# A change to a kernel

A Trainium2 kernel in raw Bass. Each change is traced through the code before it is run; then its result is given, and at the end why.

## The inputs

From the reference program:

~~~python
kernel_name = 'mk_xattn_ffn_d1_seqx_r8_8a0d96'
~~~

The reference program's inputs, by name, type and shape:

~~~text
x: float32 [16, 64, 256]
ctx_2048: float32 [16, 64, 256]
L0_xattn_gamma: float32 []
L0_ffn_w_gate: float32 [1024, 256]
L0_ffn_w_up: float32 [1024, 256]
L0_ffn_w_down: float32 [256, 1024]
L0_ffn_ln_weight: float32 [1024]
~~~

## The kernel

This version passes the check below.

~~~python
from contextlib import ExitStack
import concourse.bass as bass
from concourse import mybir
ALU = mybir.AluOpType
ACT = mybir.ActivationFunctionType
AX = mybir.AxisListType
F32 = mybir.dt.float32
BF16 = mybir.dt.bfloat16
P = 128
B, D, L = 16, 64, 256
HEADS = 8
DH = D // HEADS
ROWS = B * D
T = ROWS // P
BH = P // DH
HALF = BH // 2
HID = 1024
PARTS = 3
REP = DH * PARTS
STACK = REP * PARTS
STACK_M = STACK + PARTS
A_BANKS = 3
MBUF = 4
QT, LT, KC = L // P, L // P, L // P
IC = HID // P
NBUF = 3
LAG = 14
RING = 8
GROUP = 4
SCALE = float(DH) ** -0.5
EPS = 1e-5
RMS_EPS = 1e-6
QP = 127.0
ROUND = 12582912.0
N_W = float(HID * L)
DMA = 16
PE_CTX, PE_M, PE_OTR, PE_RET, PE_ATR = 15, 21, 64, 70, 82
PE_G0, PE_G1, PE_HTR0, PE_HTR1, PE_DOWN = 86, 88, 105, 108, 113
ACT_QK1, ACT_QK2, ACT_CTX, ACT_M, ACT_O, ACT_AQ, ACT_AT = -31, -25, 16, 20, 62, 79, 82
ACT_T0, ACT_T1, ACT_SQ, ACT_HQ, ACT_H0, ACT_H1 = 86, 87, 93, 101, 107, 108
DVE_DEN, DVE_NORM, DVE_X1, DVE_LN, DVE_AGGR, DVE_XN, DVE_AMAX = 64, 66, 69, 69, 70, 73, 73
DVE_GU0, DVE_H0, DVE_GU1, DVE_H1, DVE_HMAX, DVE_OUT = 88, 88, 89, 90, 95, 113
POOL_XHAT, POOL_QK1, POOL_QK3, POOL_M, POOL_RSTD = -29, -26, -19, 21, 71
POOL_A, POOL_HW0, POOL_HW1, POOL_CR, POOL_H = 77, 97, 100, 100, 101
SP_STORE, SP_LOAD, SP_OUT = -26, -20, 119
SP_W = (12, 13, 14, 21, 22, 23, 24, 25, 26, 27, 28, 29)
SP_LNW = 50
ACT_WS, WS_STEP, PE_W, DVE_W, POOL_WQ, DVE_WQ, WQ_STEP = 28, 5, 41, 41, 42, 44, 4
PE_WB, WB_STEP, WB_LAG = 45, 2, 0
POOL_INIT, DVE_STATS = 10, 8
BANK_CTX, BANK_M, BANK_OTR, BANK_RET, BANK_ATR, BANK_HTR0, BANK_HTR1, BANK_DOWN, BANK_W = 1, 1, 0, 0, 1, 0, 1, 0, 0
FIRST = -BH
PV_LAG = 2
PERIOD = 2 * BH
LAST = (PERIOD * (T - 1) + SP_OUT) // 2 + 2
N = BH * T
def tile_at(m, r):
    u, rest = divmod(m - r, PERIOD)
    return u if rest == 0 and 0 <= u < T else None
def half_at(m, r):
    k, rest = divmod(m - r, PERIOD // 2)
    return k if rest == 0 and 0 <= k < 2 * T else None
def unit(n):
    t, i = divmod(n, BH)
    return t, i, HALF * (i // HALF) + 2 * (i % GROUP) + (i % HALF) // GROUP
def build(nc, x, ctx_in, gamma, w_gate, w_up, w_down, ln_weight, out):
    q_scratch = nc.dram_tensor("q_scratch", (T, DH, PARTS, BH, L), BF16, kind="Internal").ap()
    k_scratch = nc.dram_tensor("k_scratch", (T, DH, PARTS, BH, L), BF16, kind="Internal").ap()
    x_rows = x.rearrange("(g b) d l -> g (b d) l", g=T)
    ctx_rows = ctx_in.rearrange("(g b) d l -> g (b d) l", g=T)
    out_rows = out.rearrange("(g b) d l -> g (b d) l", g=T)
    with ExitStack() as ctx:
        def sb(name, shape, dt=F32):
            return ctx.enter_context(nc.sbuf_tensor(name, shape, dt))
        def ps(name):
            return ctx.enter_context(nc.psum_tensor(name, [P, 512], F32))
        def sem(name):
            return ctx.enter_context(nc.semaphore(name))
        x_sb = sb("x_sb", [P, T, L])
        c_sb = sb("c_sb", [P, T, L])
        w_sb = sb("w_sb", [P, 3, HID * L // P])
        lnw = sb("lnw", [P, HID])
        gam = sb("gam", [P, 1])
        ident = sb("ident", [P, P])
        ident_b = sb("ident_b", [P, P], BF16)
        ones = sb("ones", [P, P])
        neg_half = sb("neg_half", [P, T])
        minus_one = sb("minus_one", [P, 1])
        stats = sb("stats", [P, T, 6])
        mv = sb("mv", [P, T, 2])
        rstd = sb("rstd", [P, T])
        shift = sb("shift", [P, T - 1])
        xhat = sb("xhat", [P, 2, L])
        rest = sb("rest", [P, 2, L])
        q_parts = sb("q_parts", [P, 2, PARTS, L], BF16)
        k_parts = sb("k_parts", [P, 2, PARTS, L], BF16)
        q_stack = sb("q_stack", [STACK_M, NBUF, BH, L], BF16)
        k_stack = sb("k_stack", [STACK_M, NBUF, BH, L], BF16)
        one_rows = sb("one_rows", [PARTS, L], BF16)
        mneg = sb("mneg", [P, MBUF, HALF * QT])
        mrest = sb("mrest", [P, HALF * QT])
        m_parts = sb("m_parts", [P, 2, PARTS, HALF * QT], BF16)
        mt = sb("mt", [PARTS * HALF * QT, 2, P], BF16)
        probs = sb("probs", [P, RING, LT * L])
        vt = sb("vt", [P, 2, LT, BH // 2, 2, 4 * DH])
        o_sb = sb("o_sb", [P, 2 * L])
        rden = sb("rden", [P, 2, QT, HALF])
        on = sb("on", [P, QT, 2, HALF, DH])
        x1 = sb("x1", [P, 2, L])
        stats2 = sb("stats2", [P, 6])
        mv2 = sb("mv2", [P, 2])
        rstd2 = sb("rstd2", [P, 1])
        xn = sb("xn", [P, L])
        aq = sb("aq", [P, L])
        aT = sb("aT", [P, KC, P], BF16)
        a_max = sb("a_max", [P, 1])
        a_inv = sb("a_inv", [P, 1])
        a_sig = sb("a_sig", [P, 1])
        wsum = sb("wsum", [P, 3])
        wmean = sb("wmean", [P, 3])
        winv = sb("winv", [P, 3])
        whalf = sb("whalf", [P, 1])
        tscale = sb("tscale", [P, 1])
        hscale = sb("hscale", [P, 1])
        hscale2 = sb("hscale2", [P, 1])
        hscale127 = sb("hscale127", [P, 1])
        th = sb("th", [P, 2, 512])
        gu = sb("gu", [P, 2, 512])
        h = sb("h", [P, HID])
        unused = sb("unused", [P, HID * L // P])
        hw = sb("hw", [P, HID])
        hq = sb("hq", [P, HID])
        hT = sb("hT", [P, IC, P], BF16)
        ssq = sb("ssq", [P, 2])
        hvar = sb("hvar", [P, 1])
        hrms = sb("hrms", [P, 1])
        cr = sb("cr", [P, 1])
        cr127 = sb("cr127", [P, 1])
        h_max = sb("h_max", [P, 1])
        h_inv = sb("h_inv", [P, 1])
        h_rec = sb("h_rec", [P, 1])
        h_sig = sb("h_sig", [P, 1])
        yscale = sb("yscale", [P, 1])
        y_sb = sb("y_sb", [P, 2, L])
        wgT = sb("wgT", [P, 2, KC, HID], BF16)
        wdT = sb("wdT", [P, IC, L], BF16)
        psA = [ps(f"psA{i}") for i in range(A_BANKS)]
        psB = [ps("psB0"), ps("psB1")]
        psO = ps("psO")
        psG = ps("psG")
        psU = ps("psU")
        banks = (psG, psU)
        s_x = [sem(f"x_loaded{i}") for i in range(3)]
        s_c = [sem(f"ctx_loaded{i}") for i in range(3)]
        s_w = [sem(f"w_loaded{i}") for i in range(3)]
        s_lnw = sem("lnw_loaded")
        s_rows = sem("rows_of_ones_made")
        s_ident = sem("ident_made")
        s_const = sem("const_made")
        s_vt0 = sem("vt_cleared")
        s_xvar = sem("x_variance")
        s_rstd = sem("x_rstd")
        s_xhat = sem("xhat_made")
        s_p1 = sem("first_part")
        s_r1 = sem("first_rest")
        s_p2 = sem("second_part")
        s_p3 = sem("third_part")
        s_qst = [sem(f"q_stored{i}") for i in range(2)]
        s_kst = [[sem(f"k_part{c}_stored{i}") for i in range(2)] for c in range(PARTS)]
        s_ones = [sem(f"ones_loaded{i}") for i in range(NBUF)]
        s_stack = [sem(f"stack_loaded{i}") for i in range(NBUF)]
        s_a = sem("a_scores")
        s_red = sem("row_max")
        s_ms = sem("max_split")
        s_mt = sem("max_transposed")
        s_mtsb = sem("max_rows_copied")
        s_mrow = [sem(f"max_rows_loaded{i}") for i in range(2)]
        s_b = sem("b_scores")
        s_exp = sem("exps")
        s_pv = sem("outputs_summed")
        s_ctr = sem("ctx_transposed")
        s_vt = sem("vt_ready")
        s_oev = sem("o_copied")
        s_otr = sem("o_transposed")
        s_den = sem("sums_inverted")
        s_on = sem("o_normalised")
        s_ret = sem("ret_transposed")
        s_x1 = sem("x1_made")
        s_stat2 = sem("x1_statistics")
        s_var2 = sem("x1_variance")
        s_rstd2 = sem("x1_rstd")
        s_xn = sem("x1_normalised")
        s_amax = sem("a_max_done")
        s_asig = sem("a_scale")
        s_aq = sem("a_rounded")
        s_atr = sem("a_transposed")
        s_aT = sem("aT_ready")
        s_tsc = sem("tanh_scale")
        s_g = sem("gate_done")
        s_u = sem("up_done")
        s_th = sem("tanh_done")
        s_gu = sem("gate_used")
        s_h = sem("h_done")
        s_ssq = sem("sum_of_squares")
        s_hw = sem("h_weighted")
        s_cr = sem("rms_scale")
        s_hmax = sem("h_max_done")
        s_hsig = sem("h_scale")
        s_ysc = sem("y_scale")
        s_hq = sem("h_rounded")
        s_htr = sem("h_transposed")
        s_hT = sem("hT_ready")
        s_hq_last = sem("h_rounded_dve")
        s_hT_last = sem("hT_ready_dve")
        s_y = sem("down_done")
        s_out = sem("out_made")
        s_st = [sem("out_stored0"), sem("out_stored1")]
        s_ws = sem("w_abs_sums")
        s_wt = sem("w_totals")
        s_wm = sem("w_means")
        s_wr = sem("w_rounded")
        s_wq = sem("w_limited")
        s_wtr = sem("w_transposed")
        s_wT = sem("wT_act")
        s_wTd = sem("wT_dve")
        s_dve = sem("dve_chain")
        s_pool = sem("pool_chain")
        block = ctx.enter_context(nc.Block())
        def gate_up(u, c):
            return (psA[0], psA[1]) if (u, c) == (T - 1, 1) else (psG, psU)
        WB = {PE_WB + WB_STEP * k: k for k in range(12)}
        def store(eng, t, k, c):
            src, dst, done = ((k_parts, k_scratch, s_kst[c]), (q_parts, q_scratch, s_qst))[k]
            eng.dma_start(dst[t, :, c].rearrange("d b l -> b d l"), src[:, t % 2, c, :]).then_inc(done[t % 2], DMA)
        def first_rest(eng, t, k):
            eng.wait_ge(s_p1, 2 * t + k + 1)
            eng.tensor_tensor(rest[:, k, :], (c_sb[:, t, :], xhat[:, t % 2, :])[k], (k_parts, q_parts)[k][:, t % 2, 0, :],
                              ALU.subtract).then_inc(s_r1, 1)
        def third_part(eng, t, k):
            if t >= 2:
                eng.wait_ge((s_kst[2], s_qst)[k][t % 2], (DMA, PARTS * DMA)[k] * (t // 2))
            eng.wait_ge(s_p2, 2 * t + k + 1)
            part = (k_parts, q_parts)[k]
            eng.tensor_tensor(part[:, t % 2, 2, :], rest[:, k, :], part[:, t % 2, 1, :], ALU.subtract).then_inc(s_p3, 1)
        def weigh(eng, u, c):
            eng.wait_ge(s_h, 2 * u + c + 1)
            if u:
                eng.wait_ge(s_hq, u)
            else:
                eng.wait_ge(s_lnw, 2 * DMA)
            half = slice(c * 512, (c + 1) * 512)
            eng.tensor_tensor(hw[:, half], h[:, half], lnw[:, half], ALU.mult).then_inc(s_hw, 1)
        def load_k(eng, t):
            for c in range(PARTS):
                eng.wait_ge(s_kst[c][t % 2], DMA * (t // 2 + 1))
                row = k_scratch[t, :, c].rearrange("d b l -> d (b l)")
                eng.dma_start(k_stack[REP * c:REP * (c + 1), t % NBUF].rearrange("p b l -> p (b l)"),
                              row.unsqueeze(1).to_broadcast([DH, PARTS, BH * L])).then_inc(s_stack[t % NBUF], DMA)
        def load_q(eng, t):
            eng.wait_ge(s_qst[t % 2], PARTS * DMA * (t // 2 + 1))
            rows = q_scratch[t].rearrange("d c b l -> (d c) (b l)")
            for c in range(PARTS):
                eng.dma_start(q_stack[REP * c:REP * (c + 1), t % NBUF].rearrange("p b l -> p (b l)"),
                              rows).then_inc(s_stack[t % NBUF], DMA)
        def load_ones(eng, t):
            eng.dma_start(k_stack[STACK:STACK_M, t],
                          one_rows[:, :].unsqueeze(1).to_broadcast([PARTS, BH, L])).then_inc(s_ones[t], DMA)
        @block.sync
        def _(sp):
            def load_w(k, j):
                wide = w_sb[:, k, :].rearrange("p (c n) -> p c n", c=4)
                if k < 2:
                    rows = (w_gate, w_up)[k].rearrange("(j c p) n -> j p c n", c=2, p=P)[j]
                    sp.dma_start(wide[:, j, :].rearrange("p (c n) -> p c n", c=2), rows).then_inc(s_w[k], DMA)
                else:
                    half = slice(512 * (j % 2), 512 * (j % 2 + 1))
                    sp.dma_start(wide[:, j, :], w_down[P * (j // 2):P * (j // 2 + 1), half]).then_inc(s_w[k], DMA)
            for t in range(2):
                sp.dma_start(c_sb[:, t, :], ctx_rows[t]).then_inc(s_c[t], DMA)
                sp.dma_start(x_sb[:, t, :], x_rows[t]).then_inc(s_x[t], DMA)
            for c in range(PARTS):
                sp.wait_ge((s_p1, s_p2, s_p3)[c], 2)
                store(sp, 0, 1, c)
            load_q(sp, 0)
            sp.wait_ge(s_rows, 1)
            load_ones(sp, 0)
            for m in range(2 * FIRST, 2 * LAST):
                t = tile_at(m, SP_STORE)
                if t:
                    for c in range(PARTS):
                        for k in range(2):
                            sp.wait_ge((s_p1, s_p2, s_p3)[c], 2 * t + k + 1)
                            store(sp, t, k, c)
                t = tile_at(m, SP_LOAD)
                if t:
                    if t >= NBUF:
                        sp.wait_ge(s_b, BH * (t - NBUF + 1))
                    load_k(sp, t)
                    load_q(sp, t)
                    if t < NBUF:
                        load_ones(sp, t)
                if m in SP_W:
                    load_w(*divmod(SP_W.index(m), 4))
                if m == SP_LNW:
                    sp.dma_start(lnw[:, :], ln_weight.partition_broadcast(P)).then_inc(s_lnw, DMA)
                    sp.dma_start(gam[:, :], gamma.partition_broadcast(P)).then_inc(s_lnw, DMA)
                k = half_at(m, ACT_M)
                if k is not None:
                    t, half = divmod(k, 2)
                    sp.wait_ge(s_mtsb, k + 1)
                    sp.dma_start(q_stack[STACK:STACK_M, t % NBUF, half * HALF:(half + 1) * HALF, :]
                                 .rearrange("c b (q l) -> c (b q) l", q=QT), mt[:, k % 2, :]).then_inc(s_mrow[half], DMA)
                u = tile_at(m, SP_OUT)
                if u is not None:
                    sp.wait_ge(s_out, u + 1)
                    sp.dma_start(out_rows[u], y_sb[:, u % 2, :]).then_inc(s_st[u % 2], DMA)
            for i in range(2):
                sp.wait_ge(s_st[i], DMA * (T // 2))
        @block.tensor
        def _(pe):
            read = {}
            def take(bank, reader, count):
                if bank in read:
                    pe.wait_ge(*read[bank])
                read[bank] = (reader, count)
            def keep_clock(count):
                for _ in range(count):
                    pe.matmul(psB[0][:, :], aT[:, 0, :], wgT[:, 0, 0, 0:512], start=True, stop=True)
            pe.wait_ge(s_ident, 2)
            for m in range(2 * FIRST, 2 * LAST):
                n, after = divmod(m, 2)
                if not after and 0 <= n < N:
                    t, i, bh = unit(n)
                    if i == 0:
                        pe.wait_ge(s_stack[t % NBUF], 2 * PARTS * DMA * (t // NBUF + 1))
                    if n >= A_BANKS:
                        pe.wait_ge(s_red, n - A_BANKS + 1)
                    for qt in range(QT):
                        mm = pe.matmul(psA[n % A_BANKS][:, qt * L:(qt + 1) * L],
                                       q_stack[0:STACK, t % NBUF, bh, qt * P:(qt + 1) * P],
                                       k_stack[0:STACK, t % NBUF, bh, :], start=True, stop=True)
                    mm.then_inc(s_a, 1)
                b = n - LAG
                if after and 0 <= b < N:
                    t, i, bh = unit(b)
                    if i % HALF == 0:
                        pe.wait_ge(s_mrow[i // HALF], DMA * (t + 1))
                    if b < NBUF * BH and i == 0:
                        pe.wait_ge(s_ones[t], DMA)
                    if b >= 2:
                        pe.wait_ge(s_exp, b - 1)
                    for lt in range(LT):
                        mm = pe.matmul(psB[b % 2][:, lt * L:(lt + 1) * L],
                                       k_stack[:, t % NBUF, bh, lt * P:(lt + 1) * P],
                                       q_stack[:, t % NBUF, bh, :], start=True, stop=True)
                    mm.then_inc(s_b, 1)
                g = (n - LAG - PV_LAG) // GROUP
                if after and (n - LAG - PV_LAG) % GROUP == GROUP - 1 and 0 <= g < N // GROUP:
                    t, i = divmod(g, BH // GROUP)
                    half, par = divmod(i, 2)
                    pe.wait_ge(s_exp, GROUP * (g + 1))
                    if i == 0:
                        pe.wait_ge(s_vt, 2 * (t + 1))
                        if t:
                            pe.wait_ge(s_oev, t)
                    for lt in range(LT):
                        for j in range(GROUP):
                            mm = pe.matmul(psO[32 * j:32 * (j + 1), half * L:(half + 1) * L],
                                           vt[:, t % 2, lt, half * GROUP + j, par, :],
                                           probs[:, (GROUP * g + j) % RING, lt * L:(lt + 1) * L],
                                           start=(par == 0 and lt == 0), stop=(par == 1 and lt == LT - 1))
                    mm.then_inc(s_pv, 1)
                t = tile_at(m, PE_CTX)
                if t is not None:
                    take(BANK_CTX, s_vt, 2 * (t + 1))
                    pe.wait_ge(s_c[min(t, 2)], DMA)
                    for lt in range(LT):
                        mm = pe.transpose(banks[BANK_CTX][:, lt * P:(lt + 1) * P], c_sb[:, t, lt * P:(lt + 1) * P], ident[:, :])
                    mm.then_inc(s_ctr, 1)
                k = half_at(m, PE_M)
                if k is not None:
                    take(BANK_M, s_mtsb, k + 1)
                    pe.wait_ge(s_ms, k + 1)
                    pe.transpose(banks[BANK_M][0:PARTS * HALF * QT, 0:P // 2].bitcast(BF16),
                                 m_parts[:, k % 2].rearrange("p c n -> p (c n)"), ident_b[:, :]).then_inc(s_mt, 1)
                if m == PE_W:
                    take(BANK_W, s_wm, 1)
                    pe.wait_ge(s_ws, 3)
                    pe.matmul(banks[BANK_W][:, 0:3], ones[:, :], wsum[:, :], start=True, stop=True).then_inc(s_wt, 1)
                if m in WB:
                    k = WB[m]
                    bank = banks[k % 2]
                    take(k % 2, (s_wT, s_wTd)[k % 2], k // 2 + 1)
                    w, r = divmod(k, 4)
                    pe.wait_ge(s_wq, w + 1)
                    for j in range(4):
                        if w < 2:
                            cc, kc = divmod(r, 2)
                            src = w_sb[:, w, (4 * cc + j) * L + kc * P:(4 * cc + j) * L + (kc + 1) * P]
                        else:
                            ic, hc = 2 * r + j // 2, j % 2
                            src = w_sb[:, w, hc * HID + ic * P:hc * HID + (ic + 1) * P]
                        mm = pe.transpose(bank[:, j * P:(j + 1) * P], src, ident[:, :])
                    mm.then_inc(s_wtr, 1)
                u = tile_at(m, PE_OTR)
                if u is not None:
                    take(BANK_OTR, s_on, 2 * (u + 1))
                    pe.wait_ge(s_oev, u + 1)
                    for k in range(4):
                        mm = pe.transpose(banks[BANK_OTR][:, k * P:(k + 1) * P], o_sb[:, k * P:(k + 1) * P], ident[:, :])
                    mm.then_inc(s_otr, 1)
                u = tile_at(m, PE_RET)
                if u is not None:
                    take(BANK_RET, s_x1, u + 1)
                    pe.wait_ge(s_on, 2 * (u + 1))
                    for qt in range(QT):
                        mm = pe.transpose(banks[BANK_RET][:, qt * P:(qt + 1) * P],
                                          on[:, qt].rearrange("p a b d -> p (a b d)"), ident[:, :])
                    mm.then_inc(s_ret, 1)
                u = tile_at(m, PE_ATR)
                if u is not None:
                    take(BANK_ATR, s_aT, u + 1)
                    pe.wait_ge(s_aq, u + 1)
                    for kc in range(KC):
                        mm = pe.transpose(banks[BANK_ATR][:, kc * P:(kc + 1) * P], aq[:, kc * P:(kc + 1) * P], ident[:, :])
                    mm.then_inc(s_atr, 1)
                for c, r in ((0, PE_G0), (1, PE_G1)):
                    u = tile_at(m, r)
                    if u is not None:
                        if c == 0:
                            pe.wait_ge(s_aT, u + 1)
                            pe.wait_ge(s_wT, 6)
                            pe.wait_ge(s_wTd, 6)
                        if (u, c) == (T - 1, 1):
                            pe.wait_ge(s_red, N)
                        for w, bank, done, reader in ((0, gate_up(u, c)[0], s_g, s_gu), (1, gate_up(u, c)[1], s_u, s_h)):
                            if (u, c) != (T - 1, 1):
                                take(w, reader, 2 * u + c + 1)
                            for kc in range(KC):
                                mm = pe.matmul(bank[:, :], aT[:, kc, :], wgT[:, w, kc, c * 512:(c + 1) * 512],
                                               start=(kc == 0), stop=(kc == KC - 1))
                            mm.then_inc(done, 1)
                        if (u, c) == (T - 1, 1):
                            keep_clock(4)
                            pe.wait_ge(s_h, 2 * T - 1)
                            keep_clock(4)
                            pe.wait_ge(s_h, 2 * T)
                            keep_clock(6)
                            pe.wait_ge(s_hmax, T)
                            keep_clock(2)
                for c, r in ((0, PE_HTR0), (1, PE_HTR1)):
                    u = tile_at(m, r)
                    if u is not None:
                        last = (u, c) == (T - 1, 0)
                        pe.wait_ge(*((s_hq, u + 1) if not last else (s_hq_last, 1)))
                        bank = banks[(BANK_HTR0, BANK_HTR1)[c]]
                        take((BANK_HTR0, BANK_HTR1)[c], *((s_hT, min(2 * u + c + 1, 2 * T - 1)) if not last else (s_hT_last, 1)))
                        for j in range(4):
                            ic = 4 * c + j
                            mm = pe.transpose(bank[:, j * P:(j + 1) * P], hq[:, ic * P:(ic + 1) * P], ident[:, :])
                        mm.then_inc(s_htr, 1)
                u = tile_at(m, PE_DOWN)
                if u is not None:
                    take(BANK_DOWN, s_out, u + 1)
                    for ic in range(IC):
                        if ic == 0 and u == T - 1:
                            pe.wait_ge(s_hT_last, 1)
                        elif ic % (IC // 2) == 0:
                            pe.wait_ge(s_hT, min(2 * u + ic // 4 + 1, 2 * T - 1))
                        mm = pe.matmul(banks[BANK_DOWN][:, 0:L], hT[:, ic, :], wdT[:, ic, :], start=(ic == 0), stop=(ic == IC - 1))
                    mm.then_inc(s_y, 1)
        @block.scalar
        def _(act):
            act.wait_ge(s_c[0], DMA)
            act.activation(k_parts[:, 0, 0, :], c_sb[:, 0, :], ACT.Copy).then_inc(s_p1, 1)
            act.wait_ge(s_p1, 1)
            store(act, 0, 0, 0)
            act.wait_ge(s_r1, 1)
            act.activation(k_parts[:, 0, 1, :], rest[:, 0, :], ACT.Copy).then_inc(s_p2, 1)
            act.wait_ge(s_p2, 1)
            store(act, 0, 0, 1)
            act.wait_ge(s_xhat, 1)
            act.activation(q_parts[:, 0, 0, :], xhat[:, 0, :], ACT.Copy).then_inc(s_p1, 1)
            act.wait_ge(s_p3, 1)
            store(act, 0, 0, 2)
            act.wait_ge(s_r1, 2)
            act.activation(q_parts[:, 0, 1, :], rest[:, 1, :], ACT.Copy).then_inc(s_p2, 1)
            act.wait_ge(s_p3, 2)
            load_k(act, 0)
            act.dma_start(x_sb[:, 2:T, :], x_rows[2:T].rearrange("g p l -> p g l")).then_inc(s_x[2], DMA)
            act.dma_start(c_sb[:, 2:T, :], ctx_rows[2:T].rearrange("g p l -> p g l")).then_inc(s_c[2], DMA)
            for m in range(2 * FIRST, 2 * LAST):
                n, after = divmod(m, 2)
                b = n - LAG
                if after and 0 <= b < N:
                    act.wait_ge(s_b, b + 1)
                    if b >= RING:
                        act.wait_ge(s_pv, (b - RING) // GROUP + 1)
                    act.activation(probs[:, b % RING, :], psB[b % 2][:, :], ACT.Exp, scale=SCALE).then_inc(s_exp, 1)
                t = tile_at(m, ACT_QK1)
                if t:
                    if t >= 2:
                        act.wait_ge(s_kst[0][t % 2], DMA * (t // 2))
                        act.wait_ge(s_qst[t % 2], PARTS * DMA * (t // 2))
                    act.wait_ge(s_c[min(t, 2)], DMA)
                    act.activation(k_parts[:, t % 2, 0, :], c_sb[:, t, :], ACT.Copy).then_inc(s_p1, 1)
                    act.wait_ge(s_xhat, t + 1)
                    act.activation(q_parts[:, t % 2, 0, :], xhat[:, t % 2, :], ACT.Copy).then_inc(s_p1, 1)
                t = tile_at(m, ACT_QK2)
                if t:
                    if t >= 2:
                        act.wait_ge(s_kst[1][t % 2], DMA * (t // 2))
                    for k in range(2):
                        act.wait_ge(s_r1, 2 * t + k + 1)
                        act.activation((k_parts, q_parts)[k][:, t % 2, 1, :], rest[:, k, :], ACT.Copy).then_inc(s_p2, 1)
                k, off = divmod(m - ACT_WS, WS_STEP)
                if off == 0 and 0 <= k < 3:
                    act.wait_ge(s_w[k], 4 * DMA)
                    act.activation(unused[:, :], w_sb[:, k, :], ACT.Abs,
                                   accum_out=wsum[:, k:k + 1]).then_inc(s_ws, 1)
                    act.wait_ge(s_ws, k + 1)
                k = half_at(m, ACT_M)
                if k is not None:
                    act.wait_ge(s_mt, k + 1)
                    if k >= 2:
                        act.wait_ge(s_mrow[k % 2], DMA * (k // 2))
                    act.activation(mt[:, k % 2, :], banks[BANK_M][0:PARTS * HALF * QT, 0:P // 2].bitcast(BF16),
                                   ACT.Copy).then_inc(s_mtsb, 1)
                u = tile_at(m, ACT_O)
                if u is not None:
                    act.wait_ge(s_pv, (BH // GROUP) * (u + 1))
                    if u:
                        act.wait_ge(s_otr, u)
                    act.activation(o_sb[:, :], psO[:, :], ACT.Copy).then_inc(s_oev, 1)
                if m - WB_LAG in WB and WB[m - WB_LAG] % 2 == 0:
                    k = WB[m - WB_LAG]
                    act.wait_ge(s_wtr, k + 1)
                    w, r = divmod(k, 4)
                    cc, kc = divmod(r, 2)
                    dst = wgT[:, w, kc, 512 * cc:512 * (cc + 1)] if w < 2 else wdT[:, 2 * r:2 * r + 2, :].rearrange("p a b -> p (a b)")
                    act.activation(dst, psG[:, :], ACT.Identity, bias=-ROUND).then_inc(s_wT, 1)
                u = tile_at(m, ACT_AQ)
                if u is not None:
                    act.wait_ge(s_asig, u + 1)
                    if u:
                        act.wait_ge(s_atr, u)
                    act.activation(aq[:, :], xn[:, :], ACT.Identity, bias=ROUND, scale=a_sig[:, 0:1]).then_inc(s_aq, 1)
                u = tile_at(m, ACT_AT)
                if u is not None:
                    act.wait_ge(s_atr, u + 1)
                    if u:
                        act.wait_ge(s_u, 2 * u)
                    act.activation(aT[:, :, :].rearrange("p a b -> p (a b)"), banks[BANK_ATR][:, 0:KC * P], ACT.Identity,
                                   bias=-ROUND).then_inc(s_aT, 1)
                for c, r in ((0, ACT_T0), (1, ACT_T1)):
                    u = tile_at(m, r)
                    if u is not None:
                        act.wait_ge(s_g, 2 * u + c + 1)
                        act.wait_ge(s_tsc, u + 1)
                        if u:
                            act.wait_ge(s_gu, 2 * u + c - 1)
                        act.activation(th[:, c, :], gate_up(u, c)[0][:, :], ACT.Tanh, scale=tscale[:, 0:1]).then_inc(s_th, 1)
                u = tile_at(m, ACT_SQ)
                if u is not None:
                    if u:
                        act.wait_ge(s_cr, u)
                    if u < T - 1:
                        act.wait_ge(s_h, 2 * u + 2)
                        act.activation(unused[:, 0:HID], h[:, :], ACT.Square, accum_out=ssq[:, 0:1]).then_inc(s_ssq, 1)
                    else:
                        for c in range(2):
                            act.wait_ge(s_h, 2 * u + c + 1)
                            act.activation(unused[:, c * 512:(c + 1) * 512], h[:, c * 512:(c + 1) * 512], ACT.Square,
                                           accum_out=ssq[:, c:c + 1]).then_inc(s_ssq, 1)
                u = tile_at(m, ACT_HQ)
                if u is not None:
                    act.wait_ge(s_hsig, u + 1)
                    if u:
                        act.wait_ge(s_htr, 2 * u)
                    first = 0 if u < T - 1 else HID // 2
                    act.activation(hq[:, first:HID], hw[:, first:HID], ACT.Identity, bias=ROUND,
                                   scale=h_sig[:, 0:1]).then_inc(s_hq, 1)
                for c, r, bank in ((0, ACT_H0, banks[BANK_HTR0]), (1, ACT_H1, banks[BANK_HTR1])):
                    u = tile_at(m, r)
                    if u is not None and (u, c) != (T - 1, 0):
                        act.wait_ge(s_htr, 2 * u + c + 1)
                        if u:
                            act.wait_ge(s_y, u)
                        act.activation(hT[:, 4 * c:4 * c + 4, :].rearrange("p a b -> p (a b)"), bank[:, :],
                                       ACT.Identity, bias=-ROUND).then_inc(s_hT, 1)
                t = tile_at(m, ACT_CTX)
                if t is not None:
                    act.wait_ge(s_ctr, t + 1)
                    act.wait_ge(s_vt0, 4)
                    if t >= 2:
                        act.wait_ge(s_pv, (BH // GROUP) * (t - 1))
                    src = banks[BANK_CTX][:, 0:LT * P].rearrange("p (a b i d) -> p a b i d", a=LT, i=2, d=DH)
                    for i in range(2):
                        act.activation(vt[:, t % 2, :, :, i, 2 * DH * i:2 * DH * i + DH], src[:, :, :, i, :],
                                       ACT.Copy).then_inc(s_vt, 1)
        @block.vector
        def _(dve):
            links = [0]
            def link(ins):
                links[0] += 1
                ins.then_inc(s_dve, 1)
                dve.wait_ge(s_dve, links[0])
            dve.wait_ge(s_x[0], DMA)
            link(dve.bn_stats(stats[:, 0, :], x_sb[:, 0, :]))
            dve.bn_aggr(mv[:, 0, :], stats[:, 0, :]).then_inc(s_xvar, 1)
            first_rest(dve, 0, 0)
            dve.wait_ge(s_rstd, 1)
            dve.tensor_scalar(xhat[:, 0, :], x_sb[:, 0, :], mv[:, 0, 0:1], rstd[:, 0:1],
                              ALU.subtract, ALU.mult).then_inc(s_xhat, 1)
            third_part(dve, 0, 0)
            dve.wait_ge(s_xhat, 1)
            first_rest(dve, 0, 1)
            third_part(dve, 0, 1)
            for m in range(2 * FIRST, 2 * LAST):
                n, after = divmod(m, 2)
                if m in (2 * FIRST, DVE_STATS):
                    tiles = range(1, 2) if m == 2 * FIRST else range(2, T)
                    dve.wait_ge(s_x[tiles[0]], DMA)
                    for t in tiles:
                        st = dve.bn_stats(stats[:, t, :], x_sb[:, t, :])
                    link(st)
                    for t in tiles:
                        st = dve.bn_aggr(mv[:, t, :], stats[:, t, :])
                    st.then_inc(s_xvar, 1)
                if after and 0 <= n < N:
                    k = n // HALF
                    if n % HALF == 0 and k >= MBUF:
                        dve.wait_ge(s_ms, k - MBUF + 1)
                    bh = unit(n)[2]
                    dve.wait_ge(s_a, n + 1)
                    dve.tensor_reduce(mneg[:, k % MBUF, QT * (bh % HALF):QT * (bh % HALF + 1)],
                                      psA[n % A_BANKS][:, :].rearrange("p (q l) -> p q l", q=QT), AX.X, ALU.max,
                                      negate=True).then_inc(s_red, 1)
                if m == DVE_W:
                    dve.wait_ge(s_wt, 1)
                    link(dve.tensor_scalar(wmean[:, :], banks[BANK_W][:, 0:3], 1.0 / N_W, EPS, ALU.mult, ALU.max))
                    link(dve.reciprocal(winv[:, :], wmean[:, :]))
                    dve.tensor_scalar(whalf[:, :], wmean[:, 0:1], 0.5, None, ALU.mult).then_inc(s_wm, 1)
                k, off = divmod(m - DVE_WQ, WQ_STEP)
                if off == 0 and 0 <= k < 3:
                    dve.wait_ge(s_wr, k + 1)
                    dve.tensor_scalar(w_sb[:, k, :], w_sb[:, k, :], ROUND - 1.0, ROUND + 1.0, ALU.max,
                                      ALU.min).then_inc(s_wq, 1)
                if m - WB_LAG in WB and WB[m - WB_LAG] % 2 == 1:
                    k = WB[m - WB_LAG]
                    w, r = divmod(k, 4)
                    cc, kc = divmod(r, 2)
                    dst = wgT[:, w, kc, 512 * cc:512 * (cc + 1)] if w < 2 else wdT[:, 2 * r:2 * r + 2, :].rearrange("p a b -> p (a b)")
                    dve.wait_ge(s_wtr, k + 1)
                    dve.tensor_scalar(dst, psU[:, :], ROUND, None, ALU.subtract).then_inc(s_wTd, 1)
                u = tile_at(m, DVE_DEN)
                if u is not None:
                    dve.wait_ge(s_otr, u + 1)
                    o = banks[BANK_OTR][:, :].rearrange("p (a q b d) -> p a q b d", a=2, q=QT, d=2 * DH)
                    if u:
                        dve.wait_ge(s_on, 2 * u)
                    dve.reciprocal(rden[:, :, :, :], o[:, :, :, :, DH]).then_inc(s_den, 1)
                u = tile_at(m, DVE_NORM)
                if u is not None:
                    dve.wait_ge(s_den, u + 1)
                    if u:
                        dve.wait_ge(s_ret, u)
                    o = banks[BANK_OTR][:, :].rearrange("p (a q b d) -> p a q b d", a=2, q=QT, d=2 * DH)
                    for a in range(2):
                        dve.tensor_tensor(on[:, :, a], o[:, a, :, :, 0:DH],
                                          rden[:, a].unsqueeze(3).to_broadcast([P, QT, HALF, DH]),
                                          ALU.mult).then_inc(s_on, 1)
                u = tile_at(m, DVE_X1)
                if u is not None:
                    dve.wait_ge(s_ret, u + 1)
                    if u == 0:
                        dve.wait_ge(s_lnw, 2 * DMA)
                    dve.scalar_tensor_tensor(out=x1[:, u % 2, :], in0=banks[BANK_RET][:, 0:L], scalar=gam[:, 0:1],
                                             in1=x_sb[:, u, :], op0=ALU.mult, op1=ALU.add).then_inc(s_x1, 1)
                u = tile_at(m, DVE_LN)
                if u is not None:
                    dve.wait_ge(s_x1, u + 1)
                    if u:
                        dve.wait_ge(s_var2, u)
                    dve.bn_stats(stats2[:, :], x1[:, u % 2, :]).then_inc(s_stat2, 1)
                u = tile_at(m, DVE_AGGR)
                if u is not None:
                    dve.wait_ge(s_stat2, u + 1)
                    if u:
                        dve.wait_ge(s_xn, u)
                    dve.bn_aggr(mv2[:, :], stats2[:, :]).then_inc(s_var2, 1)
                u = tile_at(m, DVE_XN)
                if u is not None:
                    dve.wait_ge(s_rstd2, u + 1)
                    if u:
                        dve.wait_ge(s_aq, u)
                    dve.tensor_scalar(xn[:, :], x1[:, u % 2, :], mv2[:, 0:1], rstd2[:, 0:1], ALU.subtract,
                                      ALU.mult).then_inc(s_xn, 1)
                u = tile_at(m, DVE_AMAX)
                if u is not None:
                    dve.wait_ge(s_xn, u + 1)
                    if u:
                        dve.wait_ge(s_asig, u)
                    dve.tensor_reduce(a_max[:, :], xn[:, :], AX.X, ALU.max,
                                      apply_absolute_value=True).then_inc(s_amax, 1)
                    if u == T - 1:
                        dve.wait_ge(s_amax, u + 1)
                        link(dve.tensor_scalar(a_inv[:, :], a_max[:, :], EPS, 1.0 / QP, ALU.max, ALU.mult))
                        dve.wait_ge(s_aq, u)
                        dve.reciprocal(a_sig[:, :], a_inv[:, :]).then_inc(s_asig, 1)
                for c, r in ((0, DVE_GU0), (1, DVE_GU1)):
                    u = tile_at(m, r)
                    if u is not None:
                        dve.wait_ge(s_th, 2 * u + c + 1)
                        dve.scalar_tensor_tensor(out=gu[:, c, :], in0=th[:, c, :], scalar=1.0,
                                                 in1=gate_up(u, c)[0][:, :],
                                                 op0=ALU.add, op1=ALU.mult).then_inc(s_gu, 1)
                for c, r in ((0, DVE_H0), (1, DVE_H1)):
                    u = tile_at(m, r)
                    if u is not None:
                        dve.wait_ge(s_gu, 2 * u + c + 1)
                        dve.wait_ge(s_u, 2 * u + c + 1)
                        if u:
                            dve.wait_ge(s_ssq, u)
                            dve.wait_ge(s_hw, 2 * u)
                        dve.tensor_tensor(h[:, c * 512:(c + 1) * 512], gate_up(u, c)[1][:, :], gu[:, c, :], ALU.mult).then_inc(s_h, 1)
                u = tile_at(m, DVE_HMAX)
                if u is not None:
                    if u == T - 1:
                        weigh(dve, u, 1)
                    dve.wait_ge(s_hw, 2 * u + 2)
                    if u:
                        dve.wait_ge(s_hsig, u)
                    dve.tensor_reduce(h_max[:, :], hw[:, :], AX.X, ALU.max, apply_absolute_value=True).then_inc(s_hmax, 1)
                    if u == T - 1:
                        dve.wait_ge(s_hmax, u + 1)
                        dve.wait_ge(s_cr, u + 1)
                        link(dve.tensor_scalar(h_inv[:, :], h_max[:, :], cr127[:, 0:1], EPS / QP, ALU.mult, ALU.max))
                        link(dve.reciprocal(h_rec[:, :], h_inv[:, :]))
                        dve.wait_ge(s_hq, u)
                        dve.wait_ge(s_out, u)
                        dve.tensor_tensor(h_sig[:, :], h_rec[:, :], cr[:, :], ALU.mult).then_inc(s_hsig, 1)
                        dve.tensor_tensor(yscale[:, :], h_inv[:, :], wmean[:, 2:3], ALU.mult).then_inc(s_ysc, 1)
                        dve.wait_ge(s_hsig, u + 1)
                        dve.wait_ge(s_htr, 2 * u)
                        dve.tensor_scalar(hq[:, 0:HID // 2], hw[:, 0:HID // 2], h_sig[:, 0:1], ROUND, ALU.mult,
                                          ALU.add).then_inc(s_hq_last, 1)
                        dve.wait_ge(s_htr, 2 * T - 1)
                        dve.wait_ge(s_y, u)
                        dve.tensor_scalar(hT[:, 0:IC // 2, :].rearrange("p a b -> p (a b)"), banks[BANK_HTR0][:, :],
                                          ROUND, None, ALU.subtract).then_inc(s_hT_last, 1)
                u = tile_at(m, DVE_OUT)
                if u is not None:
                    dve.wait_ge(s_y, u + 1)
                    dve.wait_ge(s_ysc, u + 1)
                    if u >= 2:
                        dve.wait_ge(s_st[u % 2], DMA * (u // 2))
                    dve.scalar_tensor_tensor(out=y_sb[:, u % 2, :], in0=banks[BANK_DOWN][:, 0:L], scalar=yscale[:, 0:1],
                                             in1=x1[:, u % 2, :], op0=ALU.mult, op1=ALU.add).then_inc(s_out, 1)
        @block.gpsimd
        def _(pool):
            links = [0]
            def link(ins):
                links[0] += 1
                ins.then_inc(s_pool, 1)
                pool.wait_ge(s_pool, links[0])
            pool.memset(neg_half[:, :], -0.5).then_inc(s_const, 1)
            pool.memset(minus_one[:, :], -1.0).then_inc(s_const, 1)
            link(pool.memset(ident[:, :], 0.0))
            pool.affine_select(out=ident[:, :], in_=ident[:, :], compare_op=ALU.not_equal, fill=1.0, base=0,
                               pattern=[[-1, P]], channel_multiplier=1).then_inc(s_ident, 1)
            pool.wait_ge(s_ident, 1)
            pool.tensor_copy(ident_b[:, :], ident[:, :]).then_inc(s_ident, 1)
            pool.memset(one_rows[:, :], 1.0).then_inc(s_rows, 1)
            pool.memset(ones[:, :], 1.0).then_inc(s_const, 1)
            pool.wait_ge(s_const, 3)
            pool.wait_ge(s_xvar, 1)
            link(pool.tensor_scalar(rstd[:, 0:1], mv[:, 0, 1:2], 1.0, EPS, ALU.mult, ALU.add))
            pool.tensor_tensor(rstd[:, 0:1], rstd[:, 0:1], neg_half[:, 0:1], ALU.pow).then_inc(s_rstd, 1)
            def rstd_of(a, b):
                link(pool.tensor_scalar(rstd[:, a:b], mv[:, a:b, 1], 1.0, EPS, ALU.mult, ALU.add))
                link(pool.tensor_tensor(rstd[:, a:b], rstd[:, a:b], neg_half[:, a:b], ALU.pow))
                link(pool.tensor_tensor(shift[:, a - 1:b - 1], mv[:, a:b, 0], rstd[:, a:b], ALU.mult))
                link(pool.tensor_scalar(shift[:, a - 1:b - 1], shift[:, a - 1:b - 1], -1.0, 0.0, ALU.mult, ALU.add))
            pool.wait_ge(s_xvar, 2)
            rstd_of(1, 2)
            link(pool.memset(vt[:, :, :, :, :, :], 0.0))
            for i in range(2):
                for b in range(2):
                    pool.memset(vt[:, b, :, :, i, 2 * DH * i + DH:2 * DH * i + DH + 1], 1.0).then_inc(s_vt0, 1)
            for m in range(2 * FIRST, 2 * LAST):
                n, after = divmod(m, 2)
                t = tile_at(m, POOL_XHAT)
                if t:
                    if t >= 2:
                        pool.wait_ge(s_p1, 2 * t - 2)
                    pool.tensor_scalar(xhat[:, t % 2, :], x_sb[:, t, :], rstd[:, t:t + 1], shift[:, t - 1:t],
                                       ALU.mult, ALU.add).then_inc(s_xhat, 1)
                    pool.wait_ge(s_xhat, t + 1)
                t = tile_at(m, POOL_QK1)
                if t:
                    for k in range(2):
                        if t == 1:
                            pool.wait_ge(s_p3, k + 1)
                        first_rest(pool, t, k)
                t = tile_at(m, POOL_QK3)
                if t:
                    for k in range(2):
                        third_part(pool, t, k)
                if m == POOL_INIT:
                    pool.wait_ge(s_xvar, 3)
                    rstd_of(2, T)
                k, off = divmod(m - POOL_WQ, WQ_STEP)
                if off == 0 and 0 <= k < 3:
                    if k == 0:
                        pool.wait_ge(s_wm, 1)
                    pool.tensor_scalar(w_sb[:, k, :], w_sb[:, k, :], winv[:, k:k + 1], ROUND, ALU.mult,
                                       ALU.add).then_inc(s_wr, 1)
                k = half_at(m, POOL_M)
                if k is not None:
                    pool.wait_ge(s_red, HALF * (k + 1))
                    if k >= 2:
                        pool.wait_ge(s_mt, k - 1)
                    worst, part = mneg[:, k % MBUF, :], m_parts[:, k % 2]
                    link(pool.tensor_copy(part[:, 0, :], worst))
                    link(pool.tensor_tensor(mrest[:, :], worst, part[:, 0, :], ALU.subtract))
                    link(pool.tensor_copy(part[:, 1, :], mrest[:, :]))
                    pool.tensor_tensor(part[:, 2, :], mrest[:, :], part[:, 1, :], ALU.subtract).then_inc(s_ms, 1)
                u = tile_at(m, POOL_RSTD)
                if u is not None:
                    pool.wait_ge(s_var2, u + 1)
                    link(pool.tensor_scalar(rstd2[:, :], mv2[:, 1:2], 1.0, EPS, ALU.mult, ALU.add))
                    pool.tensor_tensor(rstd2[:, :], rstd2[:, :], neg_half[:, 0:1], ALU.pow).then_inc(s_rstd2, 1)
                u = tile_at(m, POOL_A)
                if u is not None:
                    if u < T - 1:
                        pool.wait_ge(s_amax, u + 1)
                        link(pool.tensor_scalar(a_inv[:, :], a_max[:, :], EPS, 1.0 / QP, ALU.max, ALU.mult))
                        if u:
                            pool.wait_ge(s_aq, u)
                        else:
                            pool.wait_ge(s_wm, 1)
                        pool.tensor_tensor(a_sig[:, :], a_inv[:, :], minus_one[:, 0:1], ALU.pow).then_inc(s_asig, 1)
                    else:
                        pool.wait_ge(s_asig, T)
                    if u:
                        pool.wait_ge(s_th, 2 * u)
                    pool.tensor_tensor(tscale[:, :], a_inv[:, :], whalf[:, :], ALU.mult).then_inc(s_tsc, 1)
                    link(pool.tensor_tensor(hscale2[:, :], a_inv[:, :], wmean[:, 1:2], ALU.mult))
                    pool.wait_ge(s_tsc, u + 1)
                    link(pool.tensor_tensor(hscale[:, :], tscale[:, :], hscale2[:, :], ALU.mult))
                    link(pool.tensor_scalar(hscale127[:, :], hscale[:, :], 1.0 / QP, 0.0, ALU.mult, ALU.add))
                    link(pool.tensor_tensor(hscale2[:, :], hscale[:, :], hscale[:, :], ALU.mult))
                    link(pool.tensor_scalar(hscale2[:, :], hscale2[:, :], 1.0 / HID, 0.0, ALU.mult, ALU.add))
                for c, r in ((0, POOL_HW0), (1, POOL_HW1)):
                    u = tile_at(m, r)
                    if u is not None and 2 * u + c < 2 * T - 1:
                        weigh(pool, u, c)
                u = tile_at(m, POOL_CR)
                if u is not None:
                    pool.wait_ge(s_ssq, u + 1)
                    link(pool.tensor_scalar(hvar[:, :], ssq[:, 0:1], hscale2[:, 0:1], RMS_EPS, ALU.mult, ALU.add))
                    if u == T - 1:
                        pool.wait_ge(s_ssq, T + 1)
                        link(pool.tensor_scalar(hvar[:, :], ssq[:, 1:2], hscale2[:, 0:1], hvar[:, 0:1], ALU.mult, ALU.add))
                    link(pool.tensor_tensor(hrms[:, :], hvar[:, :], neg_half[:, 0:1], ALU.pow))
                    link(pool.tensor_tensor(cr127[:, :], hrms[:, :], hscale127[:, :], ALU.mult))
                    pool.tensor_tensor(cr[:, :], hrms[:, :], hscale[:, :], ALU.mult).then_inc(s_cr, 1)
                u = tile_at(m, POOL_H)
                if u is not None and u < T - 1:
                    pool.wait_ge(s_hmax, u + 1)
                    pool.wait_ge(s_cr, u + 1)
                    link(pool.tensor_scalar(h_inv[:, :], h_max[:, :], cr127[:, 0:1], EPS / QP, ALU.mult, ALU.max))
                    link(pool.tensor_tensor(h_rec[:, :], h_inv[:, :], minus_one[:, 0:1], ALU.pow))
                    if u:
                        pool.wait_ge(s_hq, u)
                        pool.wait_ge(s_out, u)
                    pool.tensor_tensor(h_sig[:, :], h_rec[:, :], cr[:, :], ALU.mult).then_inc(s_hsig, 1)
                    pool.tensor_tensor(yscale[:, :], h_inv[:, :], wmean[:, 2:3], ALU.mult).then_inc(s_ysc, 1)
_INS = ["x", "ctx_2048", "L0_xattn_gamma", "L0_ffn_w_gate", "L0_ffn_w_up", "L0_ffn_w_down", "L0_ffn_ln_weight"]
def kernel(**inputs):
    import numpy as _np
    import concourse.bacc as _bacc
    from concourse import mybir as _mybir
    from concourse.bass_utils import run_bass_kernel_spmd as _run
    nc = _bacc.Bacc("TRN2", target_bir_lowering=False, num_devices=1)
    arrays, args = {}, []
    for name in _INS:
        a = _np.ascontiguousarray(inputs[name])
        arrays[f"in_{name}_dram"] = a
        args.append(nc.dram_tensor(f"in_{name}_dram", a.shape, _mybir.dt.from_np(a.dtype), kind="ExternalInput").ap())
    args.append(nc.dram_tensor("out_0_dram", (B, D, L), F32, kind="ExternalOutput").ap())
    build(nc, *args)
    r = _run(nc, [arrays], core_ids=[0])
    return r.results[0]["out_0_dram"]
~~~

## The check

Each version is built for the chip and then run in the instruction-level simulator with its race detector on. The run must end, and the outputs must be finite and agree with the reference within bounds. A version can fail by a data race, a semaphore race, a deadlock, NaN or inf, wrong values, a read of memory that it has not written, or a refusal by the build. The simulator fills memory that was never written with NaN and refuses most reads of bytes that still belong to an earlier tile. The race detector takes semaphore waits and drains, with what follows from them, as order. Queue order serves between TensorE's matmuls and transposes, except in the row-tile case below; on another engine it does not order a compute instruction's write after an earlier compute instruction's read, whatever the distance. It also counts as data races, when nothing orders them, two engines on one PSUM bank and 32-partition quadrant, reads included; two matmuls from different row tiles of one tiling mode into one bank and quadrant; and two Pool instructions in which different Q7 cores both read or both write the same 16 partitions, the cores being counted from each operand's start partition. A wait on an engine's compute instruction covers its earlier compute instructions. Most reads of SBUF or PSUM bytes last written under another tensor's name are refused, padding included.

## Change 1, to the kernel above

~~~diff
--- before.py
+++ after.py
@@ -45,9 +45,9 @@
 SP_STORE, SP_LOAD, SP_OUT = -26, -20, 119
 SP_W = (12, 13, 14, 21, 22, 23, 24, 25, 26, 27, 28, 29)
 SP_LNW = 50
-ACT_WS, WS_STEP, PE_W, DVE_W, POOL_WQ, DVE_WQ, WQ_STEP = 28, 5, 41, 41, 42, 44, 4
-PE_WB, WB_STEP, WB_LAG = 45, 2, 0
-POOL_INIT, DVE_STATS = 10, 8
+ACT_WS, WS_STEP, PE_W, DVE_W, POOL_WQ, DVE_WQ, WQ_STEP = 40, 4, 51, 51, 52, 54, 5
+PE_WB, WB_STEP, WB_LAG = 56, 2, 0
+POOL_INIT, DVE_STATS = 2, 0
 BANK_CTX, BANK_M, BANK_OTR, BANK_RET, BANK_ATR, BANK_HTR0, BANK_HTR1, BANK_DOWN, BANK_W = 1, 1, 0, 0, 1, 0, 1, 0, 0
 FIRST = -BH
 PV_LAG = 2
@@ -471,6 +471,8 @@
                     mm.then_inc(s_y, 1)
         @block.scalar
         def _(act):
+            act.dma_start(x_sb[:, 2:T, :], x_rows[2:T].rearrange("g p l -> p g l")).then_inc(s_x[2], DMA)
+            act.dma_start(c_sb[:, 2:T, :], ctx_rows[2:T].rearrange("g p l -> p g l")).then_inc(s_c[2], DMA)
             act.wait_ge(s_c[0], DMA)
             act.activation(k_parts[:, 0, 0, :], c_sb[:, 0, :], ACT.Copy).then_inc(s_p1, 1)
             act.wait_ge(s_p1, 1)
@@ -487,8 +489,6 @@
             act.activation(q_parts[:, 0, 1, :], rest[:, 1, :], ACT.Copy).then_inc(s_p2, 1)
             act.wait_ge(s_p3, 2)
             load_k(act, 0)
-            act.dma_start(x_sb[:, 2:T, :], x_rows[2:T].rearrange("g p l -> p g l")).then_inc(s_x[2], DMA)
-            act.dma_start(c_sb[:, 2:T, :], ctx_rows[2:T].rearrange("g p l -> p g l")).then_inc(s_c[2], DMA)
             for m in range(2 * FIRST, 2 * LAST):
                 n, after = divmod(m, 2)
                 b = n - LAG
~~~

### Trace

1. Hunk 1 moves slots. Weight sums (ACT, `wsum`, `s_ws`) go to m=40,44,48; `PE_W` and `DVE_W` to 51 (psG, `s_wt`, `s_wm`); Pool rounding of `w_sb` to 52,57,62 (`s_wr`); DVE limiting to 54,59,64 (`s_wq`); the twelve weight transposes to m=56,58..78 (psG/psU, `s_wtr`, `s_wT`, `s_wTd`). `DVE_STATS` becomes 0 and `POOL_INIT` 2. Hunk 2 puts the x and ctx DMAs for tiles 2..7 first on ACT (`s_x[2]`, `s_c[2]`). Hunk 3 removes them after `load_k(act, 0)`.

2. T=8, PERIOD=32, N=128; m runs from -32. The moved DMAs write `x_sb[:, 2:T]` and `c_sb[:, 2:T]`, disjoint from SP's tiles 0 and 1. Nothing reads or writes them earlier, and no wait was removed. DVE waits `s_x[2]`; ACT and PE wait `s_c[min(t, 2)]`. Pool's xhat for t=2 at m=35 follows `pool.wait_ge(s_xvar, 3)`, which implies the x data.

3. Can statistics at 0 and init at 2 form a cycle? ACT at m=1 waits `s_xhat` 2, made by Pool at m=3, now behind the init. Pool waits for `s_xvar` 3 from DVE at m=0, which waits only for the DMA issued at ACT's start. No cycle. `s_xvar` counts 1, 2, 3, all from DVE. Init writes `rstd[2:8]` and `shift[1:7]`; m=3 reads `rstd[1]` and `shift[0]`.

4. Was the init's link chain at 10 needed between `rest` written at 6 and read at 13? `third_part` waits `s_p2`, and ACT raised that after `s_r1`, so the order stands. The next rewrite at 38 follows the `s_xhat` wait at 35, covering the reads at 13.

5. Weight chain: SP's last load is at m=29; ACT at 40 waits `s_w[k]` at 64. PE at 51 waits `s_ws` 3, DVE waits `s_wt`, and Pool at 52 waits `s_wm`. Pool's overwrite of `w_sb` therefore follows ACT's reads. DVE waits `s_wr` k+1 for each limit. `ones` is covered for PE by the earlier `s_ms` waits.

6. Rounding before transposes: k=0 at 56 needs `s_wq` 1 (DVE 54); k=4 at 64 needs 2 (DVE 59); k=8 at 72 needs 3 (DVE 64). DVE 64 needs Pool 62. All are earlier slots.

7. psU (bank 1): CTX at 47, M at 53, k=1 at 58, k=3 at 62, k=5 at 66, M at 69, k=7 at 70, k=9, k=11 at 78, CTX at 79. k=1 waits `s_mtsb` 3: ACT 52 waits for PE 53, which waits for `s_vt` 4 (ACT 48) and `s_ms` 3 (Pool 53, behind `s_wm` from DVE 51). No cycle. M at 69 waits `s_wTd` 3 (DVE 66); k=7 waits `s_mtsb` 4 from ACT 68, which needs PE 69. CTX at 79 waits `s_wTd` 6.

8. psG (bank 0): W at 51, k=0,2 at 56,60, then at m=64 both k=4 and `PE_OTR`. Does OTR overwrite k=4 before ACT reads it? `take` waits `s_wT` 3; ACT copies k=4 at 64 after its own m=62 `ACT_O`. ACT 62 needs `s_pv` 4 from PE 63, whose `s_exp` 16 came from ACT 59. k=6 at 68 waits `s_on` 2 (DVE 66).

9. The tightest spot: DVE at 69 waits `s_ret` 1 from PE 70. PE 70 does k=7 first, needing `s_mtsb` 4, then RET needs `s_wT` 4. ACT at 68 runs `ACT_M` (needs PE 69), then k=6 (PE 68). DVE at 69 also needs `s_lnw`, issued by SP at 50. PE through 70 needs only `s_red` 33, from DVE 65, so it never needs DVE 69. DVE 70 then copies k=7. k=8 at 72 waits `s_x1` 1, released by DVE 69. The circle stays open.

10. Other queues: ACT at 65 waits `s_xhat` 4 from Pool 67; Pool's limits before it (M 53, WQ 57,62) need nothing later. SP at 70 waits for Pool 77, reachable through DVE 73 and Pool 71; PE needs `s_mrow` for b=24 only at m=77, issued by SP at 68.

11. Final readers: gate/up at m=86 waits `s_wT` 6 and `s_wTd` 6, with the last copies at 76 and 78. `wdT` is included. First `tscale` at 77 follows `s_wm`. The three Abs writes of `unused` keep their `s_ws` waits. PSUM is a hazard by bank and quadrant, as the Trainium skill's PSUM page states; every changed reader hands its bank back through `take`.

12. Weighing: no operand, shape or count changed. The riskiest new access is OTR after k=4 in psG at m=64, closed by `take(BANK_OTR, s_on, 2 * (u + 1))` waiting on `s_wT` 3; the riskiest wait is DVE 69 against PE 70, which closes too. A pass is forecast.

Verdict before the run: it passes the check (chance of passing: 90 in 100).

### Result

The version passed the check.

## Why change 1 passed

A near version deadlocked:

~~~text
DeadlockException: Deadlock detected!
simulate(): machine quiescent with 10 timeline(s) still parked — deadlock:
  Core 0: PE waits for ACT, ACT waits for PE.
  Core 0: PE is stuck at I-538 (EventSemaphore, just before kernel.py:410): wT_act (Sem189) is 2 and must be >= 3. ACT I-2106 (Activation, kernel.py:541) would add 1, but comes 5 instructions after I-2097, where ACT is stuck; 3 more instructions would add to it.
  Core 0: ACT is stuck at I-2097 (EventSemaphore, just before kernel.py:499): b_scores (Sem142) is 18 and must be >= 19. PE I-545 (Matmult, kernel.py:353) would add 1, but comes 6 instructions after I-538, where PE is stuck; 109 more instructions would add to it.
[cut]
~~~

From that version to this one:

~~~diff
--- before.py
+++ after.py
@@ -47,6 +47,6 @@
 SP_LNW = 50
 ACT_WS, WS_STEP, PE_W, DVE_W, POOL_WQ, DVE_WQ, WQ_STEP = 40, 4, 51, 51, 52, 54, 5
-PE_WB, WB_STEP, WB_LAG = 56, 2, 1
-POOL_INIT, DVE_STATS = 10, 8
+PE_WB, WB_STEP, WB_LAG = 56, 2, 0
+POOL_INIT, DVE_STATS = 2, 0
 BANK_CTX, BANK_M, BANK_OTR, BANK_RET, BANK_ATR, BANK_HTR0, BANK_HTR1, BANK_DOWN, BANK_W = 1, 1, 0, 0, 1, 0, 1, 0, 0
 FIRST = -BH
@@ -472,4 +472,6 @@
         @block.scalar
         def _(act):
+            act.dma_start(x_sb[:, 2:T, :], x_rows[2:T].rearrange("g p l -> p g l")).then_inc(s_x[2], DMA)
+            act.dma_start(c_sb[:, 2:T, :], ctx_rows[2:T].rearrange("g p l -> p g l")).then_inc(s_c[2], DMA)
             act.wait_ge(s_c[0], DMA)
             act.activation(k_parts[:, 0, 0, :], c_sb[:, 0, :], ACT.Copy).then_inc(s_p1, 1)
@@ -488,6 +490,4 @@
             act.wait_ge(s_p3, 2)
             load_k(act, 0)
-            act.dma_start(x_sb[:, 2:T, :], x_rows[2:T].rearrange("g p l -> p g l")).then_inc(s_x[2], DMA)
-            act.dma_start(c_sb[:, 2:T, :], ctx_rows[2:T].rearrange("g p l -> p g l")).then_inc(s_c[2], DMA)
             for m in range(2 * FIRST, 2 * LAST):
                 n, after = divmod(m, 2)
~~~

The tight spot is psG at m=64. `PE_WB` = 56 with `WB_STEP` = 2 puts weight transpose k=4 there, and `PE_OTR` = 64 follows in the same slot. `take(BANK_OTR, s_on, 2 * (u + 1))` first waits on the recorded reader of bank 0, `s_wT` ≥ 3.

ACT supplies that count under `if m - WB_LAG in WB and WB[m - WB_LAG] % 2 == 0`. With `WB_LAG` = 0, ACT copies k=4 at m=64. What precedes it needs PE only up to m=63: `ACT_O` at 62 needs `s_pv` 4. PE then passes m=64 and issues b=18 at m=65.

The near version had lag 1. The copy fell at m=65, where ACT runs the Exp of b=18 first. That Exp needs `s_b` 19, which PE raises only after OTR. The message shows this circle: `wT_act` is 2 and must be 3; `b_scores` is 18 and must be 19. That I-538 is OTR's `take` is likely, from these counts.

The deciding rule comes from the code: each engine runs its program in order, and in an odd slot ACT's Exp stands before its weight copy. The near version already had 40, 51, 52, 54 and 56, so those slots do not separate hang from pass; by the circle in the message, the lag does. The early DMAs and init can also run early: only the DMA feeds DVE's m=0 statistics, which Pool's m=2 waits for.

The trace in hindsight. The forecast was right. Step 8 decided it: ACT's k=4 copy is at 64, what stands before it on ACT needs nothing later than PE 63, and the copy itself needs only the k=4 transposes that PE runs before OTR. It closes the very circle the near version ran into, without setting out the Exp at m=65 that makes the slot delicate.

Step 10 is false in "reachable through DVE 73 and Pool 71". The part SP waits for is `third_part` of t=3 at Pool 77, which precedes `POOL_A` in that slot. Pool 71 waits for `s_var2`, raised by DVE 70; DVE 73 is not required. Step 9 is false in "needs only `s_red` 33": PE through 70 also needs `s_on` 2 and `s_wTd` 3, both from DVE 66, so its conclusion that PE never needs DVE 69 still holds.

The other counts recompute correctly, among them `s_red` 33 from DVE 65 and `s_mtsb` 4. The pass settles the doubts on deadlock in steps 3, 7 and 9 for the simulator. A chip run is not run.

To carry over. When slots of a static multi-engine schedule move, find each slot where one engine refills a PSUM bank twice, and check that the reader's copy between the two stands ahead, on its own queue, of anything that waits for the filler's later work. One slot of lag can decide it.
